# A change to a kernel

A Trainium2 kernel in raw Bass. Each change is traced through the code before it is run; then its result is given, and at the end why.

## The inputs

From the reference program:

~~~python
kernel_name = 'mk_lm_tower_d1_tok_ids1024_r4_bd1f98'
~~~

The reference program's inputs, by name, type and shape:

~~~text
x: int32 [32, 128]
L0_tok_emb0: float32 [5000, 256]
L0_tok_emb1: float32 [5000, 64]
L0_tok_emb2: float32 [40000, 16]
L0_tok_emb3: float32 [217735, 4]
L0_tok_proj0: float32 [256, 256]
L0_tok_proj1: float32 [256, 64]
L0_tok_proj2: float32 [256, 16]
L0_tok_proj3: float32 [256, 4]
L0_attn_W_kqv: float32 [256, 768]
L0_attn_b_kqv: float32 [768]
L0_attn_W_proj: float32 [256, 256]
L0_attn_b_proj: float32 [256]
L0_attn_slopes: float32 [16]
L0_ffn_gate_weight: float32 [32, 256]
L0_ffn_gate_up_proj: float32 [32, 384, 256]
L0_ffn_down_proj: float32 [32, 256, 192]
~~~

## The kernel

This version passes the check below. Parts that the changes do not touch are left out, as marked.

~~~python
import concourse.bass as bass
from concourse import mybir
from contextlib import ExitStack
def kernel_body(
    nc: bass.Bass,
    tokens: bass.AP,
    emb0: bass.AP,
    emb1: bass.AP,
    emb2: bass.AP,
    emb3: bass.AP,
    proj0: bass.AP,
    proj1: bass.AP,
    proj2: bass.AP,
    proj3: bass.AP,
    w_kqv: bass.AP,
    b_kqv: bass.AP,
    w_proj: bass.AP,
    b_proj: bass.AP,
    slopes: bass.AP,
    gate_weight: bass.AP,
    gate_up_proj: bass.AP,
    down_proj: bass.AP,
    out: bass.AP,
):
    fp32, bf16, i32 = mybir.dt.float32, mybir.dt.bfloat16, mybir.dt.int32
    ALU = mybir.AluOpType
    ACT = mybir.ActivationFunctionType
    AX = mybir.AxisListType
    P = 128
    NB, S = tokens.shape
    DM = emb0.shape[1]
    KC = DM // P
    NTOK = NB * S
    EMBS = [emb0, emb1, emb2, emb3]
    PROJS = [proj0, proj1, proj2, proj3]
    WIDTHS = [e.shape[1] for e in EMBS]
    STARTS = [sum(WIDTHS[:n]) for n in range(4)]
    FIRST_ID = [sum(e.shape[0] for e in EMBS[:n]) for n in range(4)]
    EW = sum(WIDTHS)
    ER = EW - KC * P
    H = slopes.shape[0]
    D = DM // H
    NC = 4
    HC = H // NC
    PAIRS = P // (2 * D)
    NE, F2, _ = gate_up_proj.shape
    F = F2 // 2
    F1 = F - P
    CAP = 256
    CC = CAP // P
    XW = DM + NE
    NEG = 1e30
    BIG = float(1 << 24)
    EPS = 1e-5
    QSCALE = -float(D) ** -0.5
    def head_of(c, j):
        return (j // 2) * 2 * PAIRS + 2 * c + j % 2
    xrow = nc.dram_tensor("xrow", (NTOK + CAP, XW), fp32).ap()
    counts_dram = nc.dram_tensor("counts_dram", (NB, NE, S), bf16).ap()
    ctx = ExitStack()
    with ctx:
        def sb(name, shape, dt=fp32):
            return ctx.enter_context(nc.sbuf_tensor(name, shape, dt))
        def pb(name, shape, dt=fp32):
            return ctx.enter_context(nc.psum_tensor(name, shape, dt))
        def sem(name):
            return ctx.enter_context(nc.semaphore(name))
# ... lines 68 to 76 left out
        minus_half = sb("minus_half", [P, 1])
# ... lines 78 to 101 left out
        wproj = sb("wproj", [P, KC, DM])
# ... lines 103 to 106 left out
        h_all = sb("h_all", [P, NB, DM])
        hb = sb("hb", [P, 2, DM])
        st1 = sb("st1", [P, 2, 6])
        mv1 = sb("mv1", [P, 2, 2])
        ve1 = sb("ve1", [P, 2, 1])
        rs1 = sb("rs1", [P, 2, 1])
# ... lines 113 to 122 left out
        yT = sb("yT", [P, 2, DM])
        h1 = sb("h1", [P, 2, DM])
        st2 = sb("st2", [P, 2, 6])
        mv2 = sb("mv2", [P, 2, 2])
        ve2 = sb("ve2", [P, 2, 1])
        rs2 = sb("rs2", [P, 2, 1])
        xr = sb("xr", [P, 2, XW])
# ... lines 130 to 134 left out
        ex = sb("ex", [P, 2, NE])
        mask = sb("mask", [P, 2, NE], bf16)
        seen = sb("seen", [P, 2, NE], bf16)
        exm = sb("exm", [P, 2, NE])
        esum = sb("esum", [P, 2, 1])
        rsum = sb("rsum", [P, 2, 1])
# ... lines 141 to 150 left out
        before = sb("before", [NB, 2, CAP])
# ... lines 152 to 179 left out
        yT_ps, ln1T_ps = bank[5][:, 0:DM], bank[5][:, 0:DM]
        proj_ps = bank[6][:, 0:DM]
# ... lines 182 to 207 left out
        h_copied = sem("h_copied")
        st1_done = sem("st1_done")
        mv1_done = sem("mv1_done")
        var1_ready = sem("var1_ready")
        rs1_ready = sem("rs1_ready")
        hb_ready = sem("hb_ready")
# ... lines 214 to 228 left out
        y_ready = sem("y_ready")
        yT_done = sem("yT_done")
        yT_copied = sem("yT_copied")
        proj_done = sem("proj_done")
        h1_ready = sem("h1_ready")
        st2_done = sem("st2_done")
        mv2_done = sem("mv2_done")
        var2_ready = sem("var2_ready")
        rs2_ready = sem("rs2_ready")
# ... lines 238 to 241 left out
        logit_copied = sem("logit_copied")
# ... lines 243 to 247 left out
        ex_ready = sem("ex_ready")
        exm_ready = sem("exm_ready")
        rsum_ready = sem("rsum_ready")
        row_ready = sem("row_ready")
        cnt_done = sem("cnt_done")
        cnt_copied = sem("cnt_copied")
        h1_out = [sem(f"h1_out{n}") for n in range(2)]
        row_out = [sem(f"row_out{n}") for n in range(2)]
# ... lines 256 to 286 left out
        AHEAD, BEHIND = 3, 3
        FULL_LO, FULL_HI = BEHIND + 1, NB - AHEAD - 1
        def steps(eng, step):
            for i in range(-AHEAD, FULL_LO):
                step(i, i % 2, lambda lag, i=i: 0 <= i + lag < NB)
            with eng.Fori(FULL_LO // 2, FULL_HI // 2) as t:
                for par in range(2):
                    step(2 * t + par, par, lambda lag: True)
            for i in range(FULL_HI, NB + BEHIND):
                step(i, i % 2, lambda lag, i=i: 0 <= i + lag < NB)
        def known(v):
            return isinstance(v, int)
        def wait(eng, s, v):
            if not known(v) or v > 0:
                eng.wait_ge(s, v)
        @block.sync
        def _(sp):
# ... lines 304 to 310 left out
            sp.dma_start(wkqv[:], w_kqv.rearrange("(c p) n -> p c n", p=P)).then_inc(weights_in, 16)
            sp.dma_start(wproj[:], w_proj.rearrange("(c p) n -> p c n", p=P)).then_inc(weights_in, 16)
            sp.dma_start(vbias[:], b_kqv[2 * DM:3 * DM].partition_broadcast(P)).then_inc(weights_in, 16)
            sp.dma_start(pbias[:], b_proj.partition_broadcast(P)).then_inc(weights_in, 16)
            sp.wait_ge(zeros_ready, 1)
            sp.dma_start(xrow[NTOK:NTOK + CAP, :].rearrange("(c p) w -> p c w", p=P), zeros[:]).then_inc(spare_out, 16)
            sp.dma_start(out[NTOK:NTOK + CAP, :].rearrange("(c p) w -> p c w", p=P),
                         zeros[:, :, 0:DM]).then_inc(spare_out, 16)
            def step(i, par, has):
                if has(-1):
                    b, p = i - 1, 1 - par
                    wait(sp, h1_ready, b + 1)
                    sp.dma_start(out[bass.ds(b * S, S), :], h1[:, p, :]).then_inc(h1_out[p], 16)
                if has(-2):
                    b, p = i - 2, par
                    wait(sp, row_ready, b + 1)
                    sp.dma_start(xrow[bass.ds(b * S, S), :], xr[:, p, :]).then_inc(row_out[p], 16)
                if has(-3):
                    b, p = i - 3, 1 - par
                    wait(sp, cnt_copied, b + 1)
                    sp.dma_start(counts_dram[bass.ds(b, 1), :, :].rearrange("b e s -> e (b s)"),
                                 cnt[:, p, :]).then_inc(cnt_out[p], 16)
            steps(sp, step)
# ... lines 334 to 338 left out
            def load(e, p, t):
                if not (known(e) and e < 2):
                    wait(sp, guT_done, e - 1)
                    wait(sp, dnT_done, e - 1)
                rows = gate_up_proj[bass.ds(e, 1), :, :].rearrange("e (a f) h -> f (e a) h", a=2)
                sp.dma_start(gu[:, p, 0:3:2, :], rows[0:P, :, :]).then_inc(gu_in[p], 16)
                for a in range(2):
                    sp.dma_start(gu[a * F1:(a + 1) * F1, p, 1, :], rows[P:F, a, :]).then_inc(gu_in[p], 16)
                sp.dma_start(dn[:, p, :, :], down_proj[bass.ds(e, 1), :, :].rearrange("e (c p) f -> p (e c) f", p=P)
                             ).then_inc(dn_in[p], 16)
# ... lines 349 to 356 left out
        def _(pool):
            nc.gpsimd.memset(ident[:], 0.0).then_inc(pool_step, 1)
            nc.gpsimd.memset(upper_f[:], 1.0).then_inc(pool_step, 1)
            nc.gpsimd.memset(minus_half[:], -0.5)
            nc.gpsimd.iota(rel_i[:], pattern=[[1, S]], base=0, channel_multiplier=-1)
# ... lines 362 to 364 left out
            nc.gpsimd.iota(slotp_i[:], pattern=[[P, CC]], base=0, channel_multiplier=1)
            pool.wait_ge(pool_step, 2)
            nc.gpsimd.affine_select(out=ident[:], in_=ident[:], compare_op=ALU.not_equal, fill=1.0, base=0,
                                    pattern=[[-1, P]], channel_multiplier=1)
            nc.gpsimd.affine_select(out=upper_f[:], in_=upper_f[:], compare_op=ALU.is_ge, fill=0.0, base=0,
                                    pattern=[[1, P]], channel_multiplier=-1).then_inc(pool_const, 1)
            def prepare_gather(b, p, t):
                wait(pool, embT_done, b - 1)
                wait(pool, gathered[p], 64 * t)
                nc.gpsimd.tensor_copy(idx[:, p, :], ids_all[:, bass.ds(b, 1), :].rearrange("p b n -> p (b n)")
                                      ).then_inc(idx_copied, 1)
                nc.gpsimd.memset(emb[:, p, :], 0.0).then_inc(emb_clear, 1)
                wait(pool, emb_clear, b + 1)
                wait(pool, idx_copied, b + 1)
            def gather(p):
                for n in range(4):
                    nc.gpsimd.indirect_dma_start(
                        out=emb[:, p, STARTS[n]:STARTS[n] + WIDTHS[n]], out_offset=None, in_=EMBS[n],
                        in_offset=bass.IndirectOffsetOnAxis(ap=idx[:, p, n:n + 1], axis=0),
                        bounds_check=EMBS[n].shape[0] - 1, oob_is_err=False).then_inc(gathered[p], 16)
            def step(i, par, has, t):
                if has(-1):
                    b, p = i - 1, 1 - par
                    wait(pool, var2_ready, b + 1)
                    nc.gpsimd.tensor_tensor(rs2[:, p, :], ve2[:, p, :], minus_half[:], ALU.pow).then_inc(rs2_ready, 1)
                if has(2):
                    b, p = i + 2, par
                    wait(pool, var1_ready, b + 1)
                    nc.gpsimd.tensor_tensor(rs1[:, p, :], ve1[:, p, :], minus_half[:], ALU.pow).then_inc(rs1_ready, 1)
                if has(3):
                    prepare_gather(i + 3, 1 - par, t(3))
                if has(0):
                    b, p = i, par
                    wait(pool, h1_ready, b - 1)
                    nc.gpsimd.tensor_tensor(hb[:, p, :], h_all[:, bass.ds(b, 1), :].rearrange("p b n -> p (b n)"),
                                            pbias[:], ALU.add).then_inc(hb_ready, 1)
                if has(3):
                    gather(1 - par)
            pool.wait_ge(ids_ready, 1)
            pool.wait_ge(weights_in, 64)
            for i in range(-AHEAD, FULL_LO):
                step(i, i % 2, lambda lag, i=i: 0 <= i + lag < NB, lambda lag, i=i: (i + lag) // 2)
            with pool.Fori(FULL_LO // 2, FULL_HI // 2) as t:
                for par in range(2):
                    step(2 * t + par, par, lambda lag: True, lambda lag: t + (par + lag) // 2)
            for i in range(FULL_HI, NB + BEHIND):
                step(i, i % 2, lambda lag, i=i: 0 <= i + lag < NB, lambda lag, i=i: (i + lag) // 2)
            pool.wait_ge(spare_out, 32)
            for n in range(2):
                pool.wait_ge(row_out[n], 16 * NB // 2)
                pool.wait_ge(h1_out[n], 16 * NB // 2)
            def fetch(e, p, t):
                wait(pool, rows_ready, e + 1)
                wait(pool, xg_in[p], 16 * CC * t)
                wait(pool, xgT_done, e - 1)
                wait(pool, wcol_ready, e - 1)
                nc.gpsimd.tensor_copy(gidx[:, p, :], rows_all[:, bass.ds(e, 1), :].rearrange("p e c -> p (e c)")
                                      ).then_inc(gidx_copied, 1)
                pool.wait_ge(spare_out, 32)
                wait(pool, gidx_copied, e + 1)
                for c in range(CC):
                    nc.gpsimd.indirect_dma_start(
                        out=xg[:, p, c, :], out_offset=None, in_=xrow,
                        in_offset=bass.IndirectOffsetOnAxis(ap=gidx[:, p, c:c + 1], axis=0),
                        bounds_check=NTOK + CAP - 1, oob_is_err=False).then_inc(xg_in[p], 16)
            def add(e, p, t):
                if known(e) and e == 0:
                    pass
                else:
                    wait(pool, added[1 - p], 16 * CC * (t + p))
                nc.gpsimd.tensor_copy(sidx[:, p, :], rows_all[:, bass.ds(e, 1), :].rearrange("p e c -> p (e c)")
                                      ).then_inc(sidx_copied, 1)
                pool.wait_ge(spare_out, 32)
                wait(pool, eo_ready, e + 1)
                wait(pool, sidx_copied, e + 1)
                for c in range(CC):
                    nc.gpsimd.indirect_dma_start(
                        out=out, out_offset=bass.IndirectOffsetOnAxis(ap=sidx[:, p, c:c + 1], axis=0),
                        in_=eo[:, p, c, :], in_offset=None, bounds_check=NTOK + CAP - 1, oob_is_err=True,
                        compute_op=ALU.add).then_inc(added[p], 16)
            fetch(0, 0, 0)
            fetch(1, 1, 0)
# ... lines 447 to 453 left out
        def _(act):
            def exps(i, p, c):
                wait(act, min_ready, NC * i + c + 1)
                for j in range(HC):
                    last = nc.scalar.activation(sc[:, p, c, j, :], sc[:, p, c, j, :], ACT.Exp,
                                                bias=mn[:, p, c, j:j + 1], scale=-1.0)
                last.then_inc(prob_ready, 1)
            def probT_copy(i, c):
                wait(act, probT_done, NC * i + c + 1)
                wait(act, pv_done, NC * i + c - 1)
                nc.scalar.copy(pT[:, c % 2, :, :], probT_ps[c % 2][:].rearrange("p (j s) -> p j s", j=HC)
                               ).then_inc(probT_copied, 1)
            def step(i, par, has):
                if has(2):
                    b, p = i + 2, par
                    wait(act, embT_done, b + 1)
                    nc.scalar.copy(embT[:, p, 0:KC * P], embT_ps[:, 0:KC * P])
                    nc.scalar.copy(embT[0:ER, p, KC * P:], embT_ps[0:ER, KC * P:(KC + 1) * P]).then_inc(embT_copied, 1)
                if has(0):
                    exps(i, par, 0)
                if has(-1):
                    b, p = i - 1, 1 - par
                    wait(act, yT_done, b + 1)
                    nc.scalar.copy(yT[:, p, :], yT_ps).then_inc(yT_copied, 1)
                if has(2):
                    b = i + 2
                    wait(act, h_done, b + 1)
                    nc.scalar.copy(h_all[:, bass.ds(b, 1), :].rearrange("p b n -> p (b n)"), h_ps).then_inc(h_copied, 1)
                if has(0):
                    exps(i, par, 1)
                    exps(i, par, 2)
                if has(1):
                    b, p = i + 1, 1 - par
                    wait(act, ln1T_done, b + 1)
                    nc.scalar.copy(ln1T[:, p, :], ln1T_ps).then_inc(ln1T_copied, 1)
                if has(0):
                    probT_copy(i, 0)
                    exps(i, par, 3)
                    probT_copy(i, 1)
                if has(-2):
                    b, p = i - 2, par
                    wait(act, ln2T_done, b + 1)
                    nc.scalar.copy(ln2T[:, p, :], ln2T_ps).then_inc(ln2T_copied, 1)
                if has(0):
                    probT_copy(i, 2)
                    probT_copy(i, 3)
                if has(-2):
                    b, p = i - 2, par
                    wait(act, nmax_ready, b + 1)
                    nc.scalar.activation(ex[:, p, :], logits[:, p, :], ACT.Exp, bias=nmax[:, p, :]).then_inc(ex_ready, 1)
            steps(act, step)
            def weights(e, p):
                wait(act, guT_done, e + 1)
                nc.scalar.copy(guT[:, p, 0, :], guT_ps[0][:, 0:F2])
                wait(act, dnT_done, e + 1)
                nc.scalar.copy(dnT[:, p, 0, :], dnT_ps[:, 0:DM])
                nc.scalar.copy(dnT[0:F1, p, 1, :], dnT_ps[0:F1, DM:2 * DM]).then_inc(wT_copied_act, 1)
                wait(act, xgT_done, e + 1)
                nc.scalar.copy(xgT[:, p, :, :], xgT_ps[:].rearrange("p (c s) -> p c s", c=KC)).then_inc(xgT_copied, 1)
            def silus(e):
                wait(act, gate_done, 3 * e + 2)
                wait(act, hT_ready, e)
                nc.scalar.activation(silu_a[:], gate_ps, ACT.Silu)
                nc.scalar.activation(silu_b[:], mixed_ps[0:F1, :], ACT.Silu).then_inc(silu_ready, 1)
# ... lines 518 to 526 left out
        def _(dve):
            v = nc.vector
            chain = [0]
            def link(ins):
                chain[0] += 1
                ins.then_inc(dve_step, 1)
                dve.wait_ge(dve_step, chain[0])
# ... lines 534 to 556 left out
            link(last)
            v.tensor_tensor(ids_all[:].rearrange("p b n -> p n b"), low[:], shifted[:], ALU.add).then_inc(ids_ready, 1)
            dve.wait_ge(setup_T, 2)
            v.tensor_copy(projT[:], bank[0][:].rearrange("p (c n) -> p c n", c=KC))
# ... lines 561 to 575 left out
            for c in range(NC):
                for j in range(HC):
                    last = v.tensor_tensor(bias_neg[:, c, j, :], bias_neg[:, c, j, :], rel[:], ALU.add)
            last.then_inc(setup_ready, 1)
            dve.wait_ge(setup_ready, 1)
            def scores(i, p, c):
                n = NC * i + c
                wait(dve, score_done, n + 1)
                if c == 0:
                    wait(dve, pv_done, NC * (i - 1))
                v.tensor_tensor(sc[:, p, c, :, :], score_ps[c % 2][:].rearrange("p (j s) -> p j s", j=HC),
                                bias_neg[:, c, :, :], ALU.add).then_inc(score_read, 1)
                wait(dve, score_read, n + 1)
                v.tensor_reduce(mn[:, p, c, :], sc[:, p, c, :, :], axis=AX.X, op=ALU.min).then_inc(min_ready, 1)
            def variance(st, mv, ve, b, mv_done, var_ready):
                v.bn_aggr(mv, st).then_inc(mv_done, 1)
                wait(dve, mv_done, b + 1)
                v.tensor_scalar(ve, mv[:, 1:2], EPS, None, ALU.add).then_inc(var_ready, 1)
            def step(i, par, has, t):
                if has(-1):
                    b, p = i - 1, 1 - par
                    wait(dve, pv_done, NC * (b + 1))
                    v.reciprocal(rden[:, p, :], y_ps[:, :, D:D + 1].rearrange("p h o -> p (h o)")).then_inc(rden_ready, 1)
                    wait(dve, rden_ready, b + 1)
                    wait(dve, yT_done, b - 1)
                    v.tensor_tensor(y[:, p, :].rearrange("p (h d) -> p h d", h=H), y_ps[:, :, 0:D],
                                    rden[:, p, :].unsqueeze(2).to_broadcast([P, H, D]), ALU.mult).then_inc(y_ready, 1)
                if has(0):
                    scores(i, par, 0)
                    scores(i, par, 1)
                    scores(i, par, 2)
                if has(2):
                    b, p = i + 2, par
                    wait(dve, h_copied, b + 1)
                    v.bn_stats(st1[:, p, :], h_all[:, bass.ds(b, 1), :].rearrange("p b n -> p (b n)")).then_inc(st1_done, 1)
                    wait(dve, st1_done, b + 1)
                if has(0):
                    scores(i, par, 3)
                if has(2):
                    variance(st1[:, p, :], mv1[:, p, :], ve1[:, p, :], b, mv1_done, var1_ready)
                if has(-1):
                    b, p = i - 1, 1 - par
                    wait(dve, proj_done, b + 1)
                    wait(dve, hb_ready, b + 1)
                    wait(dve, h1_out[p], 16 * t(-1))
                    v.tensor_tensor(h1[:, p, :], proj_ps, hb[:, p, :], ALU.add).then_inc(h1_ready, 1)
                    wait(dve, h1_ready, b + 1)
                    v.bn_stats(st2[:, p, :], h1[:, p, :]).then_inc(st2_done, 1)
                    wait(dve, st2_done, b + 1)
                if has(1):
                    b, p = i + 1, 1 - par
                    wait(dve, qk_done, b + 1)
                    wait(dve, score_done, NC * (b - 1))
                    v.tensor_tensor(qT[:, p, :, :], q_ps, qbias[:].unsqueeze(2).to_broadcast([P, KC, S]), ALU.add)
                    v.scalar_tensor_tensor(kT[:, p, :, 0, :], k_ps, even[:],
                                           kbias_even[:].unsqueeze(2).to_broadcast([P, KC, S]), ALU.mult, ALU.add)
                    v.scalar_tensor_tensor(kT[:, p, :, 1, :], k_ps, odd[:],
                                           kbias_odd[:].unsqueeze(2).to_broadcast([P, KC, S]), ALU.mult, ALU.add
                                           ).then_inc(qk_ready, 1)
                if has(-1):
                    b, p = i - 1, 1 - par
                    variance(st2[:, p, :], mv2[:, p, :], ve2[:, p, :], b, mv2_done, var2_ready)
                if has(1):
                    b, p = i + 1, 1 - par
                    wait(dve, v_done, b + 1)
                    wait(dve, pv_done, NC * (b - 1))
                    v.tensor_tensor(vv[:, p, :, 0:D], v_ps.rearrange("p (h d) -> p h d", h=H),
                                    vbias[:].rearrange("p (h d) -> p h d", h=H), ALU.add).then_inc(v_ready, 1)
                if has(2):
                    b, p = i + 2, par
                    wait(dve, rs1_ready, b + 1)
                    wait(dve, ln1T_done, b - 1)
                    v.tensor_scalar(ln1[:, p, :], h_all[:, bass.ds(b, 1), :].rearrange("p b n -> p (b n)"),
                                    mv1[:, p, 0:1], rs1[:, p, :], ALU.subtract, ALU.mult).then_inc(ln1_ready, 1)
                if has(-1):
                    b, p = i - 1, 1 - par
                    wait(dve, rs2_ready, b + 1)
                    wait(dve, row_out[p], 16 * t(-1))
                    v.tensor_scalar(xr[:, p, 0:DM], h1[:, p, :], mv2[:, p, 0:1], rs2[:, p, :],
                                    ALU.subtract, ALU.mult).then_inc(ln2_ready, 1)
                if has(-2):
                    b, p = i - 2, par
                    wait(dve, logit_done, b + 1)
                    v.tensor_copy(logits[:, p, :], logit_ps).then_inc(logit_copied, 1)
                    wait(dve, logit_copied, b + 1)
                if has(-3):
                    b, p = i - 3, 1 - par
                    wait(dve, cnt_done, b + 1)
                    wait(dve, cnt_out[p], 16 * t(-3))
                    v.tensor_scalar(cnt[:, p, :], cnt_ps, float(CAP), None, ALU.min).then_inc(cnt_copied, 1)
                if has(-2):
                    b, p = i - 2, par
                    v.max(top8[:, p, :], logits[:, p, :]).then_inc(top8_ready, 1)
                    wait(dve, top8_ready, b + 1)
                    v.tensor_scalar(nmax[:, p, :], top8[:, p, 0:1], -1.0, None, ALU.mult).then_inc(nmax_ready, 1)
                    v.match_replace(rest[:, p, :], top8[:, p, :], logits[:, p, :], -3e38).then_inc(rest_ready, 1)
                    wait(dve, rest_ready, b + 1)
                    wait(dve, cnt_done, b - 1)
                    v.tensor_tensor(mask[:, p, :], logits[:, p, :], rest[:, p, :], ALU.not_equal).then_inc(mask_ready, 1)
                    wait(dve, mask_ready, b + 1)
                    wait(dve, seen_ready, b)
                    wait(dve, cnt_done, b)
                    v.tensor_tensor(seen[:, p, :], seen[:, 1 - p, :], mask[:, p, :], ALU.add).then_inc(seen_ready, 1)
                    wait(dve, ex_ready, b + 1)
                    v.scalar_tensor_tensor(exm[:, p, :], ex[:, p, :], 1.0, mask[:, p, :], ALU.mult, ALU.mult,
                                           accum_out=esum[:, p, :]).then_inc(exm_ready, 1)
                    wait(dve, exm_ready, b + 1)
                    v.reciprocal(rsum[:, p, :], esum[:, p, :]).then_inc(rsum_ready, 1)
                    wait(dve, rsum_ready, b + 1)
                    v.tensor_scalar(xr[:, p, DM:XW], exm[:, p, :], rsum[:, p, :], None, ALU.mult).then_inc(row_ready, 1)
            for i in range(-AHEAD, FULL_LO):
                step(i, i % 2, lambda lag, i=i: 0 <= i + lag < NB, lambda lag, i=i: (i + lag) // 2)
            with dve.Fori(FULL_LO // 2, FULL_HI // 2) as t:
                for par in range(2):
                    step(2 * t + par, par, lambda lag: True, lambda lag: t + (par + lag) // 2)
            for i in range(FULL_HI, NB + BEHIND):
                step(i, i % 2, lambda lag, i=i: 0 <= i + lag < NB, lambda lag, i=i: (i + lag) // 2)
            dve.wait_ge(cum_in, 32)
            def spread(e, p):
                wait(dve, onehot_ready, e - 1)
                v.tensor_scalar(before[:, p, :], slot_row[:], cum_p[:, bass.ds(e, 1), S - 1:S].rearrange("b e s -> b (e s)"),
                                None, ALU.is_lt).then_inc(before_ready, 1)
                wait(dve, before_ready, e + 1)
                wait(dve, rows_done, e - 1)
                v.scalar_tensor_tensor(onehot[:, p, :], slot_row[:],
                                       cum[:, bass.ds(e, 1), S - 1:S].rearrange("b e s -> b (e s)"),
                                       before[:, p, :], ALU.is_lt, ALU.subtract).then_inc(onehot_ready, 1)
            cumrow_ps = eo_ps[:, 0:CC * S].rearrange("p (c s) -> p c s", c=CC)
            base_ps = eo_ps[:, CC * S:CC * S + 2 * CC].rearrange("p (c k) -> p c k", c=CC)
            def number(e, p):
                wait(dve, rows_done, e + 1)
                for c in range(CC):
                    v.tensor_scalar(le[:, p, c, :], cumrow_ps[:, c, :], slotp[:, c:c + 1], None, ALU.is_le, ALU.add,
                                    accum_out=nle[:, p, c:c + 1])
                v.tensor_tensor(t_a[:, p, :], base_ps[:, :, 1], spare[:], ALU.mult).then_inc(row_a, 1)
                wait(dve, row_a, e + 1)
                v.tensor_tensor(t_b[:, p, :], spare[:], t_a[:, p, :], ALU.subtract).then_inc(row_b, 1)
                v.tensor_tensor(t_c[:, p, :], base_ps[:, :, 0], nle[:, p, :], ALU.add).then_inc(row_c, 1)
                wait(dve, row_b, e + 1)
                wait(dve, row_c, e + 1)
                v.tensor_tensor(rows_all[:, bass.ds(e, 1), :].rearrange("p e c -> p (e c)"), t_b[:, p, :], t_c[:, p, :],
                                ALU.add).then_inc(rows_ready, 1)
            def weights(e, p):
                wait(dve, guT_done, e + 1)
                v.tensor_copy(guT[:, p, 1, :], guT_ps[1][:, 0:F2]).then_inc(wT_copied_dve, 1)
            def take_weights(e, p, t):
                wait(dve, xg_in[p], 16 * CC * (t + 1))
                wait(dve, eo_ready, e - 1)
                v.tensor_copy(wcol[:, p, :], xg[:, p, :, bass.ds(e + DM, 1)].rearrange("p c o -> p (c o)")
                              ).then_inc(wcol_ready, 1)
            def gates(e):
                wait(dve, silu_ready, e + 1)
                wait(dve, gate_done, 3 * e + 3)
                wait(dve, eo_done, e)
                v.tensor_tensor(hT_a[:], silu_a[:], up_ps, ALU.mult)
                v.tensor_tensor(hT_b[:], silu_b[:], mixed_ps[F1:P, :], ALU.mult).then_inc(hT_ready, 1)
            def weigh(e, p, t):
                wait(dve, eo_done, e + 1)
                wait(dve, wcol_ready, e + 1)
                wait(dve, added[p], 16 * CC * t)
                for c in range(CC):
                    last = v.tensor_scalar(eo[:, p, c, :], eo_ps[:, c * DM:(c + 1) * DM], wcol[:, p, c:c + 1], None,
                                           ALU.mult)
                last.then_inc(eo_ready, 1)
# ... lines 740 to 745 left out
            def expert(e, p, t, ids, more):
                if ids:
                    spread(e + 2, p)
                gates(e)
                if ids:
                    number(e + 2, p)
                if more:
                    weights(e + 1, 1 - p)
                    take_weights(e + 1, 1 - p, t + p)
                weigh(e, p, t)
# ... lines 756 to 761 left out
        def _(pe):
# ... lines 763 to 775 left out
            def transposed(dst, src, done):
                for c in range(KC):
                    last = tr(dst[:, c * P:(c + 1) * P], src[:, c * P:(c + 1) * P], ident[:])
                last.then_inc(done, 1)
            def score(i, p, c):
                n = NC * i + c
                if c == 0:
                    wait(pe, qk_ready, i + 1)
                wait(pe, score_read, n - 1)
                if c == 1:
                    wait(pe, v_ready, i + 1)
                rows = slice(2 * D * c, 2 * D * (c + 1))
                for r in range(KC):
                    last = mm(score_ps[c % 2][:, r * 2 * S:(r + 1) * 2 * S], qT[rows, p, r, :],
                              kT[rows, p, r, :, :].rearrange("p a s -> p (a s)"), start=True, stop=True)
                last.then_inc(score_done, 1)
            def probT(i, p, c):
                n = NC * i + c
                wait(pe, prob_ready, n + 1)
                wait(pe, probT_copied, n - 1)
                for j in range(HC):
                    last = tr(probT_ps[c % 2][:, j * S:(j + 1) * S], sc[:, p, c, j, :], ident[:])
                last.then_inc(probT_done, 1)
            def pv(i, p, c):
                if c == 0:
                    wait(pe, v_ready, i + 1)
                    wait(pe, y_ready, i)
                wait(pe, probT_copied, NC * i + c + 1)
                for j in range(HC):
                    n = head_of(c, j)
                    last = mm(y_ps[:, n, :], pT[:, c % 2, j, :], vv[:, p, n, :], start=True, stop=True)
                last.then_inc(pv_done, 1)
            def step(i, par, has, t):
                if has(0):
                    score(i, par, 0)
                if has(2):
                    b, p = i + 2, par
                    wait(pe, gathered[p], 64 * (t(2) + 1))
                    wait(pe, ln2T_copied, b - 4)
                    for c in range(KC):
                        tr(embT_ps[:, c * P:(c + 1) * P], emb[:, p, c * P:(c + 1) * P], ident[:])
                    tr(embT_ps[0:ER, KC * P:(KC + 1) * P], emb[:, p, KC * P:EW], ident[:]).then_inc(embT_done, 1)
                if has(0):
                    score(i, par, 1)
                if has(-1):
                    b, p = i - 1, 1 - par
                    wait(pe, y_ready, b + 1)
                    transposed(yT_ps, y[:, p, :], yT_done)
                if has(0):
                    score(i, par, 2)
                if has(2):
                    b, p = i + 2, par
                    wait(pe, embT_copied, b + 1)
                    wait(pe, h_copied, b)
                    for c in range(KC):
                        mm(h_ps, embT[:, p, c * P:(c + 1) * P], projT[:, c, :], start=(c == 0), stop=False)
                    mm(h_ps, embT[0:ER, p, KC * P:(KC + 1) * P], projT_r[:], start=False, stop=True).then_inc(h_done, 1)
                if has(0):
                    score(i, par, 3)
                if has(-1):
                    b, p = i - 1, 1 - par
                    wait(pe, yT_copied, b + 1)
                    wait(pe, h1_ready, b)
                    wait(pe, logit_copied, b - 1)
                    wait(pe, cnt_copied, b - 2)
                    for c in range(KC):
                        last = mm(proj_ps, yT[:, p, c * P:(c + 1) * P], wproj[:, c, :], start=(c == 0), stop=(c == KC - 1))
                    last.then_inc(proj_done, 1)
                if has(1):
                    b, p = i + 1, 1 - par
                    wait(pe, ln1_ready, b + 1)
                    transposed(ln1T_ps, ln1[:, p, :], ln1T_done)
                if has(0):
                    probT(i, par, 0)
                if has(1):
                    b, p = i + 1, 1 - par
                    wait(pe, ln1T_copied, b + 1)
                    wait(pe, score_read, NC * b - 1)
                    for n, w, off in ((0, wq, 0), (1, wkqv, 0)):
                        for r in range(KC):
                            o = (n * KC + r) * S
                            for c in range(KC):
                                last = mm(bank[0][:, o:o + S], w[:, c, off + r * P:off + (r + 1) * P],
                                          ln1T[:, p, c * P:(c + 1) * P], start=(c == 0), stop=(c == KC - 1))
                    last.then_inc(qk_done, 1)
                if has(0):
                    probT(i, par, 1)
                    pv(i, par, 0)
                if has(1):
                    b, p = i + 1, 1 - par
                    wait(pe, score_read, NC * b)
                    for c in range(KC):
                        last = mm(v_ps, ln1T[:, p, c * P:(c + 1) * P], wkqv[:, c, 2 * DM:3 * DM],
                                  start=(c == 0), stop=(c == KC - 1))
                    last.then_inc(v_done, 1)
                if has(0):
                    probT(i, par, 2)
                    pv(i, par, 1)
                if has(-2):
                    b, p = i - 2, par
                    wait(pe, ln2_ready, b + 1)
                    wait(pe, h_copied, NB if known(b) and b + 5 > NB else b + 5)
                    transposed(ln2T_ps, xr[:, p, 0:DM], ln2T_done)
                if has(0):
                    probT(i, par, 3)
                    pv(i, par, 2)
                if has(-3):
                    b, p = i - 3, 1 - par
                    wait(pe, seen_ready, b + 1)
                    wait(pe, cnt_copied, b)
                    wait(pe, logit_copied, b + 1)
                    wait(pe, h1_ready, min(b + 3, NB) if known(b) else b + 3)
                    mm(cnt_ps, mask[:, p, :], upper[:], start=True, stop=False)
                    mm(cnt_ps, seen[:, 1 - p, :], ones[:], start=False, stop=True).then_inc(cnt_done, 1)
                if has(-2):
                    b, p = i - 2, par
                    wait(pe, ln2T_copied, b + 1)
                    wait(pe, logit_copied, b)
                    wait(pe, cnt_copied, b - 1)
                    wait(pe, h1_ready, min(b + 2, NB) if known(b) else b + 2)
                    for c in range(KC):
                        last = mm(logit_ps, ln2T[:, p, c * P:(c + 1) * P], gateT[:, c, :], start=(c == 0), stop=(c == KC - 1))
                    last.then_inc(logit_done, 1)
                if has(0):
                    pv(i, par, 3)
            for i in range(-AHEAD, FULL_LO):
                step(i, i % 2, lambda lag, i=i: 0 <= i + lag < NB, lambda lag, i=i: (i + lag) // 2)
            with pe.Fori(FULL_LO // 2, FULL_HI // 2) as t:
                for par in range(2):
                    step(2 * t + par, par, lambda lag: True, lambda lag: t + (par + lag) // 2)
            for i in range(FULL_HI, NB + BEHIND):
                step(i, i % 2, lambda lag, i=i: 0 <= i + lag < NB, lambda lag, i=i: (i + lag) // 2)
            pe.wait_ge(cnt_copied, NB)
            pe.wait_ge(cum_in, 32)
            def rows(e, p):
                wait(pe, onehot_ready, e + 1)
                wait(pe, rows_ready, e)
                wait(pe, eo_ready, e - 2)
                for c in range(CC):
                    mm(eo_ps[:, c * S:(c + 1) * S], onehot[:, p, c * P:(c + 1) * P],
                       cum[:, bass.ds(e, 1), :].rearrange("b e s -> b (e s)"), start=True, stop=True)
                for c in range(CC):
                    o = CC * S + 2 * c
                    last = mm(eo_ps[:, o:o + 2], onehot[:, p, c * P:(c + 1) * P], seq_col[:], start=True, stop=True)
                last.then_inc(rows_done, 1)
# ... lines 921 to 933 left out
            def tokensT(e, p, t):
                wait(pe, xg_in[p], 16 * CC * (t + 1))
                for k in range(KC):
                    for c in range(CC):
                        last = tr(xgT_ps[:, k * CAP + c * P:k * CAP + (c + 1) * P], xg[:, p, c, k * P:(k + 1) * P], ident[:])
                last.then_inc(xgT_done, 1)
            def gate_up(e, p):
                wait(pe, wT_copied_act, e + 1)
                wait(pe, wT_copied_dve, e + 1)
                wait(pe, xgT_copied, e + 1)
                for m, dst in enumerate((gate_ps, mixed_ps, up_ps)):
                    for k in range(KC):
                        last = mm(dst, guT[:, p, k, m * P:(m + 1) * P], xgT[:, p, k, :], start=(k == 0), stop=(k == KC - 1))
                    last.then_inc(gate_done, 1)
            def down(e, p):
                wait(pe, hT_ready, e + 1)
                wait(pe, eo_ready, e)
                wait(pe, rows_ready, min(e + 3, NE) if known(e) else e + 3)
                for c in range(CC):
                    cs = slice(c * P, (c + 1) * P)
                    o = eo_ps[:, c * DM:(c + 1) * DM]
                    mm(o, hT_a[:, cs], dnT[:, p, 0, :], start=True, stop=False)
                    last = mm(o, hT_b[:, cs], dnT[0:F1, p, 1, :], start=False, stop=True)
                last.then_inc(eo_done, 1)
# ... lines 958 to 961 left out
            def expert(e, p, t, ids, more):
                gate_up(e, p)
                if ids:
                    rows(e + 2, p)
                if more:
                    weightsT(e + 1, 1 - p, t + p)
                    tokensT(e + 1, 1 - p, t + p)
                down(e, p)
# ... lines 970 to 974 left out
_INS = ['x', 'L0_tok_emb0', 'L0_tok_emb1', 'L0_tok_emb2', 'L0_tok_emb3', 'L0_tok_proj0', 'L0_tok_proj1', 'L0_tok_proj2',
        'L0_tok_proj3', 'L0_attn_W_kqv', 'L0_attn_b_kqv', 'L0_attn_W_proj', 'L0_attn_b_proj', 'L0_attn_slopes',
        'L0_ffn_gate_weight', 'L0_ffn_gate_up_proj', 'L0_ffn_down_proj']
_SPARE = 256
def kernel(**inputs):
# ... lines 980 to 985 left out
    for name in _INS:
        a = _np.ascontiguousarray(inputs[name])
        arrays[f"in_{name}_dram"] = a
        args.append(nc.dram_tensor(f"in_{name}_dram", a.shape, _mybir.dt.from_np(a.dtype), kind="ExternalInput").ap())
    nb, s = inputs['x'].shape
    dm = inputs['L0_tok_emb0'].shape[1]
    args.append(nc.dram_tensor("out_0_dram", (nb * s + _SPARE, dm), _mybir.dt.float32, kind="ExternalOutput").ap())
# ... lines 993 to 996 left out
~~~

## The check

Each version is built for the chip and then run in the instruction-level simulator with its race detector on. The run must end, and the outputs must be finite and agree with the reference within bounds. A version can fail by a data race, a semaphore race, a deadlock, NaN or inf, wrong values, a read of memory that it has not written, or a refusal by the build. The simulator fills memory that was never written with NaN and refuses most reads of bytes that still belong to an earlier tile. The race detector takes semaphore waits and drains, with what follows from them, as order. Queue order serves between TensorE's matmuls and transposes, except in the row-tile case below; on another engine it does not order a compute instruction's write after an earlier compute instruction's read, whatever the distance. It also counts as data races, when nothing orders them, two engines on one PSUM bank and 32-partition quadrant, reads included; two matmuls from different row tiles of one tiling mode into one bank and quadrant; and two Pool instructions in which different Q7 cores both read or both write the same 16 partitions, the cores being counted from each operand's start partition. A wait on an engine's compute instruction covers its earlier compute instructions. Most reads of SBUF or PSUM bytes last written under another tensor's name are refused, padding included.

## Change 1, to the kernel above

~~~diff
--- before.py
+++ after.py
@@ -317,14 +317,14 @@
             sp.dma_start(out[NTOK:NTOK + CAP, :].rearrange("(c p) w -> p c w", p=P),
                          zeros[:, :, 0:DM]).then_inc(spare_out, 16)
             def step(i, par, has):
+                if has(-3):
+                    b, p = i - 3, 1 - par
+                    wait(sp, row_ready, b + 1)
+                    sp.dma_start(xrow[bass.ds(b * S, S), :], xr[:, p, :]).then_inc(row_out[p], 16)
                 if has(-1):
                     b, p = i - 1, 1 - par
                     wait(sp, h1_ready, b + 1)
                     sp.dma_start(out[bass.ds(b * S, S), :], h1[:, p, :]).then_inc(h1_out[p], 16)
-                if has(-2):
-                    b, p = i - 2, par
-                    wait(sp, row_ready, b + 1)
-                    sp.dma_start(xrow[bass.ds(b * S, S), :], xr[:, p, :]).then_inc(row_out[p], 16)
                 if has(-3):
                     b, p = i - 3, 1 - par
                     wait(sp, cnt_copied, b + 1)
@@ -383,23 +383,24 @@
                         in_offset=bass.IndirectOffsetOnAxis(ap=idx[:, p, n:n + 1], axis=0),
                         bounds_check=EMBS[n].shape[0] - 1, oob_is_err=False).then_inc(gathered[p], 16)
             def step(i, par, has, t):
-                if has(-1):
-                    b, p = i - 1, 1 - par
-                    wait(pool, var2_ready, b + 1)
-                    nc.gpsimd.tensor_tensor(rs2[:, p, :], ve2[:, p, :], minus_half[:], ALU.pow).then_inc(rs2_ready, 1)
-                if has(2):
-                    b, p = i + 2, par
-                    wait(pool, var1_ready, b + 1)
-                    nc.gpsimd.tensor_tensor(rs1[:, p, :], ve1[:, p, :], minus_half[:], ALU.pow).then_inc(rs1_ready, 1)
                 if has(3):
                     prepare_gather(i + 3, 1 - par, t(3))
                 if has(0):
                     b, p = i, par
+                    wait(pool, h_copied, b + 1)
                     wait(pool, h1_ready, b - 1)
                     nc.gpsimd.tensor_tensor(hb[:, p, :], h_all[:, bass.ds(b, 1), :].rearrange("p b n -> p (b n)"),
                                             pbias[:], ALU.add).then_inc(hb_ready, 1)
                 if has(3):
                     gather(1 - par)
+                if has(2):
+                    b, p = i + 2, par
+                    wait(pool, var1_ready, b + 1)
+                    nc.gpsimd.tensor_tensor(rs1[:, p, :], ve1[:, p, :], minus_half[:], ALU.pow).then_inc(rs1_ready, 1)
+                if has(-1):
+                    b, p = i - 1, 1 - par
+                    wait(pool, var2_ready, b + 1)
+                    nc.gpsimd.tensor_tensor(rs2[:, p, :], ve2[:, p, :], minus_half[:], ALU.pow).then_inc(rs2_ready, 1)
             pool.wait_ge(ids_ready, 1)
             pool.wait_ge(weights_in, 64)
             for i in range(-AHEAD, FULL_LO):
@@ -471,16 +472,12 @@
                     nc.scalar.copy(embT[0:ER, p, KC * P:], embT_ps[0:ER, KC * P:(KC + 1) * P]).then_inc(embT_copied, 1)
                 if has(0):
                     exps(i, par, 0)
-                if has(-1):
-                    b, p = i - 1, 1 - par
-                    wait(act, yT_done, b + 1)
-                    nc.scalar.copy(yT[:, p, :], yT_ps).then_inc(yT_copied, 1)
+                    exps(i, par, 1)
                 if has(2):
                     b = i + 2
                     wait(act, h_done, b + 1)
                     nc.scalar.copy(h_all[:, bass.ds(b, 1), :].rearrange("p b n -> p (b n)"), h_ps).then_inc(h_copied, 1)
                 if has(0):
-                    exps(i, par, 1)
                     exps(i, par, 2)
                 if has(1):
                     b, p = i + 1, 1 - par
@@ -489,13 +486,18 @@
                 if has(0):
                     probT_copy(i, 0)
                     exps(i, par, 3)
+                if has(-1):
+                    b, p = i - 1, 1 - par
+                    wait(act, yT_done, b + 1)
+                    nc.scalar.copy(yT[:, p, :], yT_ps).then_inc(yT_copied, 1)
+                if has(0):
                     probT_copy(i, 1)
+                    probT_copy(i, 2)
                 if has(-2):
                     b, p = i - 2, par
                     wait(act, ln2T_done, b + 1)
                     nc.scalar.copy(ln2T[:, p, :], ln2T_ps).then_inc(ln2T_copied, 1)
                 if has(0):
-                    probT_copy(i, 2)
                     probT_copy(i, 3)
                 if has(-2):
                     b, p = i - 2, par
@@ -592,6 +594,25 @@
                 wait(dve, mv_done, b + 1)
                 v.tensor_scalar(ve, mv[:, 1:2], EPS, None, ALU.add).then_inc(var_ready, 1)
             def step(i, par, has, t):
+                if has(0):
+                    scores(i, par, 0)
+                if has(-3):
+                    b, p = i - 3, 1 - par
+                    wait(dve, ex_ready, b + 1)
+                    v.scalar_tensor_tensor(exm[:, p, :], ex[:, p, :], 1.0, mask[:, p, :], ALU.mult, ALU.mult,
+                                           accum_out=esum[:, p, :]).then_inc(exm_ready, 1)
+                    wait(dve, exm_ready, b + 1)
+                    v.reciprocal(rsum[:, p, :], esum[:, p, :]).then_inc(rsum_ready, 1)
+                    wait(dve, rsum_ready, b + 1)
+                    v.tensor_scalar(xr[:, p, DM:XW], exm[:, p, :], rsum[:, p, :], None, ALU.mult).then_inc(row_ready, 1)
+                if has(0):
+                    scores(i, par, 1)
+                    scores(i, par, 2)
+                if has(2):
+                    b, p = i + 2, par
+                    wait(dve, h_copied, b + 1)
+                    v.bn_stats(st1[:, p, :], h_all[:, bass.ds(b, 1), :].rearrange("p b n -> p (b n)")).then_inc(st1_done, 1)
+                    wait(dve, st1_done, b + 1)
                 if has(-1):
                     b, p = i - 1, 1 - par
                     wait(dve, pv_done, NC * (b + 1))
@@ -601,27 +622,10 @@
                     v.tensor_tensor(y[:, p, :].rearrange("p (h d) -> p h d", h=H), y_ps[:, :, 0:D],
                                     rden[:, p, :].unsqueeze(2).to_broadcast([P, H, D]), ALU.mult).then_inc(y_ready, 1)
                 if has(0):
-                    scores(i, par, 0)
-                    scores(i, par, 1)
-                    scores(i, par, 2)
+                    scores(i, par, 3)
                 if has(2):
                     b, p = i + 2, par
-                    wait(dve, h_copied, b + 1)
-                    v.bn_stats(st1[:, p, :], h_all[:, bass.ds(b, 1), :].rearrange("p b n -> p (b n)")).then_inc(st1_done, 1)
-                    wait(dve, st1_done, b + 1)
-                if has(0):
-                    scores(i, par, 3)
-                if has(2):
                     variance(st1[:, p, :], mv1[:, p, :], ve1[:, p, :], b, mv1_done, var1_ready)
-                if has(-1):
-                    b, p = i - 1, 1 - par
-                    wait(dve, proj_done, b + 1)
-                    wait(dve, hb_ready, b + 1)
-                    wait(dve, h1_out[p], 16 * t(-1))
-                    v.tensor_tensor(h1[:, p, :], proj_ps, hb[:, p, :], ALU.add).then_inc(h1_ready, 1)
-                    wait(dve, h1_ready, b + 1)
-                    v.bn_stats(st2[:, p, :], h1[:, p, :]).then_inc(st2_done, 1)
-                    wait(dve, st2_done, b + 1)
                 if has(1):
                     b, p = i + 1, 1 - par
                     wait(dve, qk_done, b + 1)
@@ -634,7 +638,13 @@
                                            ).then_inc(qk_ready, 1)
                 if has(-1):
                     b, p = i - 1, 1 - par
-                    variance(st2[:, p, :], mv2[:, p, :], ve2[:, p, :], b, mv2_done, var2_ready)
+                    wait(dve, proj_done, b + 1)
+                    wait(dve, hb_ready, b + 1)
+                    wait(dve, h1_out[p], 16 * t(-1))
+                    v.tensor_tensor(h1[:, p, :], proj_ps, hb[:, p, :], ALU.add).then_inc(h1_ready, 1)
+                    wait(dve, h1_ready, b + 1)
+                    v.bn_stats(st2[:, p, :], h1[:, p, :]).then_inc(st2_done, 1)
+                    wait(dve, st2_done, b + 1)
                 if has(1):
                     b, p = i + 1, 1 - par
                     wait(dve, v_done, b + 1)
@@ -649,6 +659,7 @@
                                     mv1[:, p, 0:1], rs1[:, p, :], ALU.subtract, ALU.mult).then_inc(ln1_ready, 1)
                 if has(-1):
                     b, p = i - 1, 1 - par
+                    variance(st2[:, p, :], mv2[:, p, :], ve2[:, p, :], b, mv2_done, var2_ready)
                     wait(dve, rs2_ready, b + 1)
                     wait(dve, row_out[p], 16 * t(-1))
                     v.tensor_scalar(xr[:, p, 0:DM], h1[:, p, :], mv2[:, p, 0:1], rs2[:, p, :],
@@ -676,13 +687,6 @@
                     wait(dve, seen_ready, b)
                     wait(dve, cnt_done, b)
                     v.tensor_tensor(seen[:, p, :], seen[:, 1 - p, :], mask[:, p, :], ALU.add).then_inc(seen_ready, 1)
-                    wait(dve, ex_ready, b + 1)
-                    v.scalar_tensor_tensor(exm[:, p, :], ex[:, p, :], 1.0, mask[:, p, :], ALU.mult, ALU.mult,
-                                           accum_out=esum[:, p, :]).then_inc(exm_ready, 1)
-                    wait(dve, exm_ready, b + 1)
-                    v.reciprocal(rsum[:, p, :], esum[:, p, :]).then_inc(rsum_ready, 1)
-                    wait(dve, rsum_ready, b + 1)
-                    v.tensor_scalar(xr[:, p, DM:XW], exm[:, p, :], rsum[:, p, :], None, ALU.mult).then_inc(row_ready, 1)
             for i in range(-AHEAD, FULL_LO):
                 step(i, i % 2, lambda lag, i=i: 0 <= i + lag < NB, lambda lag, i=i: (i + lag) // 2)
             with dve.Fori(FULL_LO // 2, FULL_HI // 2) as t:
@@ -811,6 +815,7 @@
                 if has(2):
                     b, p = i + 2, par
                     wait(pe, gathered[p], 64 * (t(2) + 1))
+                    wait(pe, h_copied, b)
                     wait(pe, ln2T_copied, b - 4)
                     for c in range(KC):
                         tr(embT_ps[:, c * P:(c + 1) * P], emb[:, p, c * P:(c + 1) * P], ident[:])
@@ -818,32 +823,23 @@
                 if has(0):
                     score(i, par, 1)
                 if has(-1):
-                    b, p = i - 1, 1 - par
-                    wait(pe, y_ready, b + 1)
-                    transposed(yT_ps, y[:, p, :], yT_done)
+                    pv(i - 1, 1 - par, 2)
                 if has(0):
                     score(i, par, 2)
                 if has(2):
                     b, p = i + 2, par
                     wait(pe, embT_copied, b + 1)
-                    wait(pe, h_copied, b)
                     for c in range(KC):
                         mm(h_ps, embT[:, p, c * P:(c + 1) * P], projT[:, c, :], start=(c == 0), stop=False)
                     mm(h_ps, embT[0:ER, p, KC * P:(KC + 1) * P], projT_r[:], start=False, stop=True).then_inc(h_done, 1)
+                if has(-1):
+                    pv(i - 1, 1 - par, 3)
                 if has(0):
                     score(i, par, 3)
-                if has(-1):
-                    b, p = i - 1, 1 - par
-                    wait(pe, yT_copied, b + 1)
-                    wait(pe, h1_ready, b)
-                    wait(pe, logit_copied, b - 1)
-                    wait(pe, cnt_copied, b - 2)
-                    for c in range(KC):
-                        last = mm(proj_ps, yT[:, p, c * P:(c + 1) * P], wproj[:, c, :], start=(c == 0), stop=(c == KC - 1))
-                    last.then_inc(proj_done, 1)
                 if has(1):
                     b, p = i + 1, 1 - par
                     wait(pe, ln1_ready, b + 1)
+                    wait(pe, yT_copied, b - 2)
                     transposed(ln1T_ps, ln1[:, p, :], ln1T_done)
                 if has(0):
                     probT(i, par, 0)
@@ -858,8 +854,22 @@
                                 last = mm(bank[0][:, o:o + S], w[:, c, off + r * P:off + (r + 1) * P],
                                           ln1T[:, p, c * P:(c + 1) * P], start=(c == 0), stop=(c == KC - 1))
                     last.then_inc(qk_done, 1)
+                if has(-1):
+                    b, p = i - 1, 1 - par
+                    wait(pe, y_ready, b + 1)
+                    transposed(yT_ps, y[:, p, :], yT_done)
                 if has(0):
                     probT(i, par, 1)
+                if has(-1):
+                    b, p = i - 1, 1 - par
+                    wait(pe, yT_copied, b + 1)
+                    wait(pe, h1_ready, b)
+                    wait(pe, logit_copied, b - 1)
+                    wait(pe, cnt_copied, b - 2)
+                    for c in range(KC):
+                        last = mm(proj_ps, yT[:, p, c * P:(c + 1) * P], wproj[:, c, :], start=(c == 0), stop=(c == KC - 1))
+                    last.then_inc(proj_done, 1)
+                if has(0):
                     pv(i, par, 0)
                 if has(1):
                     b, p = i + 1, 1 - par
@@ -878,7 +888,6 @@
                     transposed(ln2T_ps, xr[:, p, 0:DM], ln2T_done)
                 if has(0):
                     probT(i, par, 3)
-                    pv(i, par, 2)
                 if has(-3):
                     b, p = i - 3, 1 - par
                     wait(pe, seen_ready, b + 1)
@@ -896,8 +905,6 @@
                     for c in range(KC):
                         last = mm(logit_ps, ln2T[:, p, c * P:(c + 1) * P], gateT[:, c, :], start=(c == 0), stop=(c == KC - 1))
                     last.then_inc(logit_done, 1)
-                if has(0):
-                    pv(i, par, 3)
             for i in range(-AHEAD, FULL_LO):
                 step(i, i % 2, lambda lag, i=i: 0 <= i + lag < NB, lambda lag, i=i: (i + lag) // 2)
             with pe.Fori(FULL_LO // 2, FULL_HI // 2) as t:
~~~

### Trace

1. The hunks in order.
- SP: the `xrow` store moves from lag -2 to lag -3, ahead of the `out` store (`xr`, `row_ready`, `row_out`).
- Pool: a step becomes `prepare_gather`, `hb`, `gather`, `rs1`, `rs2`. `hb` gains a wait on `h_copied` b+1.
- ACT: `exps` 1 precedes the `h_all` copy. The `yT` copy moves behind `exps` 3, and `probT_copy` 2 precedes the `ln2T` copy.
- DVE: the `exm`/`rsum`/`xr[:, p, DM:XW]` group moves to lag -3, behind scores 0. `y` follows `bn_stats` of `st1`, `h1` follows the q/k copies, and the second variance follows `ln1`.
- PE: `h_copied` b is awaited before `embT`. `pv` 2 and 3 move into the next step. `ln1T` gains `yT_copied` b-2. `yT` follows q/k, and `proj` follows probT 1.

2. Late row group, RAW. For batch b, `mask` and `nmax` are issued in DVE step b+2, ACT writes `ex` at the end of its step b+2, and `exm` runs in DVE step b+3 after `wait(dve, ex_ready, b + 1)`. The mask was already awaited through `mask_ready`. At i=3 this is batch 0 with `p = 1 - par = 0`, the right slot.

3. Late row group, WAR on `ex`, `mask`, `nmax` and `logits`. Does batch b+2 overwrite them early? DVE writes `logits`, `nmax` and `mask` of b+2 in step b+4, after step b+3 awaited `ex_ready` b+1 and `exm_ready` b+1. ACT writes `ex` of b+2 only after `nmax_ready` b+3, which follows that `exm`. `esum` is protected by the `rsum_ready` wait. `exm` and `rsum` are read by the row write; its `row_ready` leads to the SP store and `row_out`, which DVE awaits in step b+3, before `exm` of b+2 in step b+5. Closed.

4. `xr` now lives a step longer. In step i, DVE writes `xr[:, p, 0:DM]` for b=i-1, the slot of i-3, after `wait(dve, row_out[p], 16 * t(-1))`. At i=5, b=4: t(-1)=2, value 32, met by the stores of batches 0 and 2. Batch 2 is stored first in SP step 5, after `row_ready` 3 from early DVE step 5. A middle trip i=8 needs 16*3=48: batches 1, 3, 5, with 5 stored in SP step 8. SP's previous step ends on `cnt_copied` i-3, set in DVE step i-1, so no circle arises. PE's read of `xr` b for `ln2T` precedes `logit_done` b+1, hence `row_ready` b+1. The last trip, i=NB+2, stores NB-1.

5. Bank 5 holds `yT_ps` and `ln1T_ps`, and their order is reversed. Does `ln1T` hit a `yT` still being read? In step i it waits on `yT_copied` b-2 = i-1, covering `yT` of i-2, the last issued. `yT` of i-1 comes after q/k awaited `ln1T_copied` i+2. Once has(1) is false, all earlier `ln1T` copies have been awaited. Closed.

6. Bank 6 holds `proj_ps`. The definitions of `logit_ps` and `cnt_ps` are left out, but the waits treat them as sharing it. In step i, `proj` waits on `h1_ready` i-1, `logit_copied` i-2 and `cnt_copied` i-3, covering `logit` of i-3 and `cnt` of i-4, both last issued in step i-1. `cnt` then waits on `h1_ready` i. `logit` does not await `cnt` of i-3, yet DVE reads `cnt_ps` only after waiting on `logit_done` i-1, so no read coincides. That DVE order is intact.

7. `embT_ps`, `h_ps`, `ln2T_ps`: definitions left out. Even if all share one bank, `embT` b now follows `h_copied` b and `ln2T_copied` b-4, the last `h` and `ln2T` issued; `h` follows `embT_copied` b+1; `ln2T` follows `h_copied` i+3. The wait taken from the `h` matmul is earlier in the same queue, so it still holds.

8. `pv` 2 and 3 are delayed. `y_ps`: `pv(i,0)` waits on `y_ready` i, and DVE's `y` of i-1 waits on `pv_done` 4i, so deferred writes and reads do not meet. `pT`: `probT_copy(i,0)` waits on `pv_done` 4i-1, which is `pv(i-1,2)`; copy 1 needs 4i; copy 2 needs 4i+1. `vv` of i+1 reuses the slot of i-1 after `pv_done` 4i, which includes the deferred pair. `sc` of i follows `pv_done` 4(i-1). `rden` of i-1 overwrites i-3, and `pv_done` 4i implies `y_ready` i-1, so that read is finished. The `pv_done` count stays in order c=0..3, and i=NB issues the last pair.

9. SBUF slots of moved DVE work. `h1` of b needs `h1_out` of b-2. The `ln2` read of `h1`, `mv2` and `rs2` of b-2 is ordered by `logit_done` b-1, awaited in step b, ahead of step b+1. `st2` and `ve2` are closed by `mv2_done` and `rs2_ready`. `y` waits on `yT_done` b-1. The variance blocks set `b, p` again, so no stale names appear. ACT's `yT` write awaits `yT_done` b+1, which covers PE's earlier `proj` b-2.

10. Pool. `hb` was formerly ordered after the `h_all` copy through `var1_ready`, and with `rs1` moved it still is, through the previous step's `rs1`; `wait(pool, h_copied, b + 1)` states the RAW order directly. `h1_ready` b-1 protects `hb` of b-2. Since `rs1` precedes `rs2` on Pool and DVE awaits `rs1_ready` before issuing the second variance, there is no circular wait. Operands start at the same partitions as before, so the core mapping is unchanged. `tensor_tensor` on SBUF is still legal there.

11. Deadlock, steady step i=6.
- PE: score 0, `embT` 8, score 1, `pv(5,2)` [probT_copied 23, ACT step 5], score 2, `h` 8, `pv(5,3)` [24, step 5], score 3, `ln1T` 7, probT 0, q/k.
- DVE: scores 0, row 3 [`ex_ready` 4, ACT step 5], scores 1 and 2, `bn_stats` [`h_copied` 9], `y` 5 [`pv_done` 24], scores 3.
- ACT: `embT` copy, `exps` 0 and 1, `h` copy, `exps` 2, `ln1T` copy, `probT_copy` 0, `exps` 3, `yT` copy.
Could `yT` sitting behind `exps` 3 lock? Scores 3 needs `pv_done` 24 and score 3, neither of which needs the `yT` copy. `yT` needs `y_ready` 6, already before scores 3. Then `proj`, `pv(6,0)`, v, probT 2, `pv(6,1)`, and ACT copies 2, `ln2T`, 3 need only earlier items: copy 3 waits on `pv_done` 26, which is `pv(6,1)`.
DVE `h1` needs `proj_done` 6 and `hb_ready` 6 from Pool step 5; PE `cnt` then needs `h1_ready` 6. Acyclic.

12. Head and tail. At i=-3 only the gather runs. At i=-2, -1 and 0, `embT` waits on `h_copied` 0, 1 and 2, all from earlier ACT steps. At i=NB, `pv(NB-1,2)` and `pv(NB-1,3)`, then `yT` and `proj`, have their producers. At NB+2 the last row group precedes the last count copy, so the later `cnt_copied` NB still covers it; Pool still awaits all `row_out`. Expert setup is partly left out, but no changed write escapes those final waits.

13. Weighing. No fault survives. The riskiest new access is `ln1T` into bank 5 ahead of `yT`, closed by `wait(pe, yT_copied, b - 2)`. Next is the `xr` slot held a step longer, closed by `wait(dve, row_out[p], 16 * t(-1))` with SP storing the row first. The forecast is a pass.

Verdict before the run: it passes the check (chance of passing: 90 in 100).

### Result

The version passed the check.

## Why change 1 passed

A near version failed with a data race:

~~~text
RaceCondition: Single-core race (core 0)
READ(mv1) without proper synchronization with prior op WRITE(mv1) which is DVE instruction #108, but this READ is only synchronized with DVE instructions through #106.
Prior Instruction I-1435 : DVE BNStatsAggregate out=[dt.float32@mv1_set:[[4, 128], [1, 2]]] in=[dt.float32@st1_set:[[12, 128], [1, 6]]]  update:S[mv1_done]++1
[cut]
~~~

From that version to this one:

~~~diff
--- before.py
+++ after.py
@@ -625,4 +625,5 @@
                     scores(i, par, 3)
                 if has(2):
+                    b, p = i + 2, par
                     variance(st1[:, p, :], mv1[:, p, :], ve1[:, p, :], b, mv1_done, var1_ready)
                 if has(1):
@@ -644,4 +645,5 @@
                     wait(dve, h1_ready, b + 1)
                     v.bn_stats(st2[:, p, :], h1[:, p, :]).then_inc(st2_done, 1)
+                    wait(dve, st2_done, b + 1)
                 if has(1):
                     b, p = i + 1, 1 - par
@@ -659,6 +661,4 @@
                     b, p = i - 1, 1 - par
                     variance(st2[:, p, :], mv2[:, p, :], ve2[:, p, :], b, mv2_done, var2_ready)
-                if has(-1):
-                    b, p = i - 1, 1 - par
                     wait(dve, rs2_ready, b + 1)
                     wait(dve, row_out[p], 16 * t(-1))
~~~

The easiest place to break was DVE's first `variance` call. In the old order only `scores(i, par, 3)` stood between the `bn_stats` block and that call, so `b, p = i + 2, par` carried over. The change puts the `y` block there, which sets `b, p = i - 1, 1 - par`. The passing version sets `b, p = i + 2, par` again directly before `variance(st1[:, p, :], mv1[:, p, :], ...)`.

The near version lacks that line. From i=1, where has(-1) first holds, it uses b=i-1. At i=1 the wait inside `variance` becomes `mv1_done` 1, yet three aggregates (batches 0 to 2) have already counted. The wait passes at once and `v.tensor_scalar(ve, mv[:, 1:2], ...)` is not ordered after the fresh `bn_aggr`. The message shows this pair: a READ of `mv1` against BNStatsAggregate #108, synchronized only through #106. That the first report falls at i=1 is likely, since no trip is printed. The slot would also be the wrong one, 1-par; its effect on values was not run.

The deciding rule is in the Trainium skill's VectorE page: the DRAIN does not make a same-engine read-after-write safe, a semaphore does. The message enforces the same rule.

On a chip. No chip run of this version is shown, and a pass in the simulator leaves that open.

The trace in hindsight. The forecast was right. Step 9 decided it: "The variance blocks set `b, p` again, so no stale names appear" is the line whose absence broke the near version. It gave the check one sentence and did not say that the moved `y` block now rebinds both names between `bn_stats` and `variance`; step 13 ranked bank 5 and `xr` as riskier.



Steps 6, 7 and 12 rest partly on left-out definitions or setup. The pass settles, for the simulator, the doubts about banks and lags in steps 5 to 8 and the wait cycle in step 11.

To carry over. When a block that rebinds shared Python names such as `b, p` is moved between two guarded blocks of an unrolled step, check that each later block sets them again, because a stale index can turn a semaphore wait into one already met.
